# A change to a kernel

A Trainium2 kernel in raw Bass. Each change is traced through the code before it is run; then its result is given, and at the end why.

## The inputs

From the reference program:

~~~python
kernel_name = 'mk_adj_preln_d4_adj_r2_f3cd3f'
~~~

The reference program's inputs, by name, type and shape:

~~~text
x: float32 [2048, 512]
adj: float32 [2048, 2048]
L0_gnn_W_seq: float32 [512, 512]
L0_gnn_a1: float32 [32]
L0_gnn_a2: float32 [32]
L0_gnn_W_out: float32 [512, 512]
L0_gnn_b_out: float32 [512]
L1_gnn_W1: float32 [512, 64]
L1_gnn_W2: float32 [64, 64]
L1_gnn_W3: float32 [512, 64]
L1_gnn_U1_0: float32 [512, 512]
L1_gnn_U1_1: float32 [512, 512]
L1_gnn_U2_0: float32 [512, 512]
L1_gnn_U2_1: float32 [512, 512]
L1_gnn_gamma: float32 [512]
L1_gnn_beta: float32 [512]
L2_gnn_W: float32 [8, 512, 64]
L2_gnn_a1: float32 [8, 64]
L2_gnn_a2: float32 [8, 64]
L2_gnn_W1: float32 [256, 512]
L2_gnn_b1: float32 [256]
L2_gnn_W2: float32 [128, 256]
L2_gnn_b2: float32 [128]
L2_gnn_W3: float32 [256, 128]
L2_gnn_b3: float32 [256]
L2_gnn_W4: float32 [512, 256]
L2_gnn_b4: float32 [512]
L3_gnn_W_q: float32 [512, 512]
L3_gnn_b_q: float32 [512]
L3_gnn_W_k: float32 [512, 512]
L3_gnn_b_k: float32 [512]
L3_gnn_W_v: float32 [512, 512]
L3_gnn_b_v: float32 [512]
~~~

## The kernel

This version passes the check below. Parts that the changes do not touch are left out, as marked.

~~~python
from contextlib import ExitStack
import numpy as np
import concourse.bass as bass
from concourse import mybir
F32 = mybir.dt.float32
BF16 = mybir.dt.bfloat16
ALU = mybir.AluOpType
ACT = mybir.ActivationFunctionType
AX = mybir.AxisListType
N = 2048
D = 512
P = 128
NT = N // P
KC = D // P
PARTS = 3
EPS = 1e-5
class Link:
    def __init__(self, eng, sem, base=0):
        self.eng, self.sem, self.base, self.k = eng, sem, base, 0
    def __call__(self, ins):
        self.k += 1
        ins.then_inc(self.sem, 1)
        self.eng.wait_ge(self.sem, self.base + self.k)
# ... lines 24 to 33 left out
def cols(t, width):
    return bass.ds(t * width, width)
class Program:
# ... lines 37 to 50 left out
    def sb(self, name, shape, dt=F32):
        return self.ctx.enter_context(self.nc.sbuf_tensor(f"{name}_{self.n}", shape, dt))
    def ps(self, name, shape, dt=F32):
        return self.ctx.enter_context(self.nc.psum_tensor(f"{name}_{self.n}", shape, dt))
    def sem(self, name):
        sem = self.nc.alloc_semaphore(f"{name}_{self.n}")
        if not name.rstrip("01").endswith("stored"):
            self.sems.append(sem)
        return sem
    def passed(self, eng):
        eng.sem_inc(self.ticks, 1)
    def block(self):
        return self.ctx.enter_context(self.nc.Block())
# ... lines 64 to 67 left out
        block = pr.block()
# ... lines 69 to 79 left out
def transpose_adjacency(pr, c, adj, adjT_dram):
    nc = pr.nc
    adjT = c["adjT"]
    with pr.stage():
        raw = [pr.sb(f"raw{u}", [P, N]) for u in range(2)]
        cast = [pr.sb(f"cast{u}", [P, N], BF16) for u in range(2)]
        turned = [pr.ps(f"turned{u}", [P, NT, P], BF16) for u in range(2)]
        loaded = [pr.sem(f"loaded{u}") for u in range(2)]
        cast_done = pr.sem("cast_done")
        turn_done = pr.sem("turn_done")
        kept = pr.sem("kept")
        stored = pr.sem("stored")
        block = pr.block()
# ... lines 93 to 104 left out
        def _(dve):
            dve.sem_inc(cast_done, 2)
            with dve.Fori(0, NT // 2) as i:
                for u in range(2):
                    dve.wait_ge(loaded[u], 16 * i + 16)
                    dve.wait_ge(turn_done, 2 * i + u + 1)
                    nc.vector.tensor_copy(cast[u][:], raw[u][:]).then_inc(cast_done, 1)
# ... lines 112 to 122 left out
        def _(act):
            act.sem_inc(kept, 2)
            with act.Fori(0, NT // 2) as i:
                for u in range(2):
                    act.wait_ge(turn_done, 2 * i + u + 3)
                    nc.scalar.copy(adjT[:, :, cols(2 * i + u, P)], turned[u][:]).then_inc(kept, 1)
def reload_adjacency(pr, c, adjT_dram):
    with pr.stage():
        loaded = pr.sem("loaded")
        block = pr.block()
        @block.sync
# ... lines 134 to 139 stand in the diff
    x = [pr.sb(f"x{u}", [P, D]) for u in range(2)]
    h = [pr.sb(f"h{u}", [P, D]) for u in range(2)]
# ... lines 142 to 149 left out
    turn_done, hT_done = pr.sem("turn_done"), pr.sem("hT_done")
    order = pr.sem("order")
    def load(sp):
        for u in range(2):
            sp.dma_start(x[u][:], x_dram[cols(u, P), :]).then_inc(x_loaded[u], 16)
        with sp.Fori(1, NT // 2) as i:
            for u in range(2):
                sp.wait_ge(h_done, 2 * i + u + 1)
                sp.dma_start(x[u][:], x_dram[cols(2 * i + u, P), :]).then_inc(x_loaded[u], 16)
    def dve_step(dve, i, u, h_used, h_stored=None):
        link = Link(dve, order, (2 * i + u) * 4)
# ... lines 161 to 190 left out
def heads_project(pr, c, x_dram, w, a1, a2, seq_dram, scores, H, DH):
    nc = pr.nc
    with pr.stage():
        f = norm_and_turn(pr, c, x_dram)
        wsb = pr.sb("w", [P, KC, D])
        arow = pr.sb("arow", [P, 2, D])
        seq = [pr.sb(f"seq{u}", [P, D]) for u in range(2)]
        prod = [pr.sb(f"prod{v}", [P, H, DH]) for v in range(2)]
        proj = [pr.ps(f"proj{u}", [P, D]) for u in range(2)]
        w_loaded, a_loaded = pr.sem("w_loaded"), pr.sem("a_loaded")
        proj_done, seq_done, scored = pr.sem("proj_done"), pr.sem("seq_done"), pr.sem("scored")
        stored = [pr.sem(f"stored{u}") for u in range(2)]
        order = pr.sem("order_scores")
        block = pr.block()
        @block.sync
        def _(sp):
            sp.dma_start(wsb[:], w.rearrange("(k p) n -> p k n", p=P)).then_inc(w_loaded, 16)
            for v, a in enumerate((a1, a2)):
                sp.dma_start(arow[:, v, :], a.broadcast_to([P, D])).then_inc(a_loaded, 16)
            f["load"](sp)
        @block.gpsimd
        def _(pool):
            with pool.Fori(0, NT // 2) as i:
                for u in range(2):
                    pool.wait_ge(seq_done, 2 * i + u + 3)
                    pool.dma_start(seq_dram[cols(2 * i + u, P), :], seq[u][:]).then_inc(stored[u], 16)
            for u in range(2):
                pool.wait_ge(stored[u], 16 * (NT // 2))
# ... lines 219 to 241 left out
            pe.sem_inc(f["turn_done"], 2)
# ... lines 243 to 254 left out
        def _(act):
# ... lines 256 to 260 left out
            def copy_out(i, u):
                t = 2 * i + u
                act.wait_ge(proj_done, t + 3)
                act.wait_ge(scored, t + 1)
# ... lines 265 to 270 stand in the diff
        top = pr.sb("top", [P, H])
        top_all = pr.sb("top_all", [P, H])
# ... lines 273 to 275 left out
        order, top_done, all_done = pr.sem("order"), pr.sem("top_done"), pr.sem("all_done")
        turn_done, rows_done, stored = pr.sem("turn_done"), pr.sem("rows_done"), pr.sem("stored")
        a, b = scores[:, 0], scores[:, 1]
        wide = top_all[:].unsqueeze(1).broadcast_to([P, NT, H])
        block = pr.block()
        @block.vector
        def _(dve):
# ... lines 283 to 288 stand in the diff
            link(nc.vector.tensor_tensor(work[1][:], a, wide, ALU.add))
            link(nc.vector.tensor_scalar(work[2][:], work[1][:], 0.0, None, ALU.min))
            link(nc.vector.tensor_scalar(work[1][:], work[1][:], 0.0, None, ALU.max))
        @block.gpsimd
        def _(pool):
            pool.wait_ge(top_done, 1)
            nc.gpsimd.partition_all_reduce(top_all[:], top[:], P, bass.bass_isa.ReduceOp.max).then_inc(all_done, 1)
        @block.tensor
        def _(pe):
            for t in range(NT):
                ins = nc.tensor.transpose(turned[:, t, :], scores[:, 0, t, :], c["id32"][:])
            ins.then_inc(turn_done, 1)
# ... lines 301 to 310 left out
        def _(sp):
            sp.wait_ge(rows_done, 1)
            sp.dma_start(arow_dram[0:H, :], rows[:]).then_inc(stored, 16)
            sp.wait_ge(stored, 16)
def heads_attend(pr, c, fac, seq_dram, arow_dram, hid_dram, H, DH, g, HG):
    nc = pr.nc
    adjT = c["adjT"]
    W = DH + 1
    CG = HG * DH
    per = 512 // (2 * W)
    banks = -(-NT // per)
    h0 = g * HG
# ... lines 323 to 381 stand in the diff
            total = [t0, t1]
            total_done, T_done = pr.sem("total_done"), pr.sem("T_done")
            with nc.Block() as block:
# ... lines 385 to 397 left out
                def _(act):
                    act.sem_inc(T_done, 2)
                    with act.Fori(0, NT // 2) as i:
# ... lines 401 to 407 stand in the diff
        q = pr.sb("q", [P, NT, W])
# ... lines 409 to 465 stand in the diff
                    for m in range(NM):
                        j = NM * jq + m
                        pe.wait_ge(mask_done, h * NT + j + 1)
                        for t in range(NT):
                            for p in range(PARTS):
                                ins = nc.tensor.matmul(acc[t // per][:, t % per].rearrange("p v w -> p (v w)"),
                                                       M[m][:, t * P:(t + 1) * P],
                                                       R[:, bass.ds(j, 1), p, cols(h, 2 * W)].rearrange("p t w -> p (t w)"),
# ... lines 474 to 490 stand in the diff
            for buf, src, sem in sp_loads:
                eng.dma_start(buf[u][:], src(u)).then_inc(sem[u], 16)
        with eng.Fori(1, NT // 2) as i:
            for u in range(2):
                for s in freed:
                    eng.wait_ge(s, 2 * i + u + 1)
                for buf, src, sem in sp_loads:
                    eng.dma_start(buf[u][:], src(2 * i + u)).then_inc(sem[u], 16)
# ... lines 499 to 503 left out
        hid, x, y, low, e = ([pr.sb(f"{n}{u}", [P, D]) for u in range(2)] for n in ("hid", "x", "y", "low", "e"))
# ... lines 505 to 509 left out
        turn_done, hT_done, prod_done, low_done, e_done, out_done, order, order2 = (
            pr.sem(n) for n in ("turn_done", "hT_done", "prod_done", "low_done", "e_done", "out_done", "order", "order_sum"))
        block = pr.block()
        @block.sync
        def _(sp):
            sp.dma_start(wsb[:], w.rearrange("(k p) n -> p k n", p=P)).then_inc(w_loaded, 16)
            sp.dma_start(bsb[:], brow.broadcast_to([P, D])).then_inc(w_loaded, 16)
            tile_loads(pr, [(hid, lambda t: hid_dram[cols(t, P), :], hid_loaded),
                            (x, lambda t: x_dram[cols(t, P), :], x_loaded)])(sp, [out_done])
        @block.gpsimd
        def _(pool):
            with pool.Fori(0, NT // 2) as i:
                for u in range(2):
                    pool.wait_ge(out_done, 2 * i + u + 3)
                    pool.dma_start(out_dram[cols(2 * i + u, P), :], y[u][:]).then_inc(stored[u], 16)
            for u in range(2):
                pool.wait_ge(stored[u], 16 * (NT // 2))
# ... lines 527 to 584 left out
def features_keys(pr, c, x_dram, h_dram, w1, w2, w3, QW, K):
    nc = pr.nc
    with pr.stage():
        f = norm_and_turn(pr, c, x_dram)
        w1s, w3s, w2s = pr.sb("w1", [P, KC, 64]), pr.sb("w3", [P, KC, 64]), pr.sb("w2", [64, 64])
# ... lines 590 to 595 left out
        block = pr.block()
        @block.sync
        def _(sp):
            sp.dma_start(w1s[:], w1.rearrange("(k p) n -> p k n", p=P)).then_inc(w_loaded, 16)
            sp.dma_start(w3s[:], w3.rearrange("(k p) n -> p k n", p=P)).then_inc(w_loaded, 16)
            sp.dma_start(w2s[:], w2).then_inc(w_loaded, 16)
            f["load"](sp)
        @block.gpsimd
        def _(pool):
            with pool.Fori(0, NT // 2) as i:
                for u in range(2):
                    pool.wait_ge(f["h_done"], 2 * i + u + 3)
                    pool.dma_start(h_dram[cols(2 * i + u, P), :], f["h"][u][:]).then_inc(stored[u], 16)
            for u in range(2):
                pool.wait_ge(stored[u], 16 * (NT // 2))
        @block.vector
        def _(dve):
            dve.sem_inc(f["h_done"], 2)
            with dve.Fori(0, NT // 2) as i:
                for u in range(2):
                    f["dve_step"](dve, i, u, [f["turn_done"]], stored)
        @block.tensor
        def _(pe):
            pe.sem_inc(f["turn_done"], 2)
# ... lines 620 to 635 left out
        def _(act):
# ... lines 637 to 640 left out
            def copy_out(i, u):
                t = 2 * i + u
                act.wait_ge(kq_done, t + 3)
                nc.scalar.copy(qT[:], kq[:, 1, :]).then_inc(q_done, 1)
                nc.scalar.copy(K[:, cols(t, P)], kq[:, 0, :])
                act.wait_ge(qw_done, t + 1)
                nc.scalar.copy(QW[:, cols(t, P)], qw[:]).then_inc(copied, 1)
            one_ahead(act, front, copy_out)
def walk(pr, c, s, xf_dram, xf_new, z_dram, z_new, u1):
    nc = pr.nc
# ... lines 651 to 686 stand in the diff
        inv = [pr.sb(f"inv{u}", [P, 1]) for u in range(2)]
        acc = [pr.ps(f"acc{u}", [P, D]) for u in range(2)]
# ... lines 689 to 694 left out
        acc_done, new_done, turn_done, nT_done, prod_done, z_done, order = (
            pr.sem(n) for n in ("acc_done", "new_done", "turn_done", "nT_done", "prod_done", "z_done", "order_walk"))
        block = pr.block()
        @block.sync
        def _(sp):
            sp.dma_start(usb[:], u1.rearrange("(k p) n -> p k n", p=P)).then_inc(u_loaded, 16)
            tile_loads(pr, [(xf, lambda t: xf_dram[cols(t, P), :], xf_loaded),
                            (z, lambda t: z_dram[cols(t, P), :], z_loaded)])(sp, [new_done, z_done])
# ... lines 703 to 758 left out
        def _(dve):
            dve.sem_inc(new_done, 2)
            dve.sem_inc(z_done, 2)
            with dve.Fori(0, NT // 2) as i:
                for u in range(2):
# ... lines 764 to 772 left out
                    nc.vector.tensor_scalar(new[u][:], new[u][:], inv[u][:, 0:1], None, ALU.mult).then_inc(new_done, 1)
                    dve.wait_ge(prod_done, t + 3)
                    dve.wait_ge(z_loaded[u], 16 * i + 16)
# ... lines 776 to 785 stand in the diff
    with pr.stage():
# ... lines 787 to 791 left out
        usb = pr.sb("u2", [P, KC, D])
        w1s, w3s, w2s = pr.sb("w1", [P, KC, 64]), pr.sb("w3", [P, KC, 64]), pr.sb("w2", [64, 64])
# ... lines 794 to 796 left out
        mx, nmx, S, goal, lo, th, F, hit, kept, low_sum, unres, thr = (
            pr.sb(n, [P, G]) for n in ("mx", "nmx", "S", "goal", "lo", "th", "F", "hit", "kept", "low_sum", "unres", "thr"))
        inv = [pr.sb(f"inv{u}", [P, G]) for u in range(2)]
        top8, sum8a, sum8b, in8 = (pr.sb(n, [P, G, 8]) for n in ("top8", "sum8a", "sum8b", "in8"))
        flag, flagT = pr.sb("flag", [P, 32]), pr.sb("flagT", [P, 32])
        flag1, flag4 = pr.sb("flag1", [P, 1]), pr.sb("flag4", [1, 4])
        flagi = pr.sb("flagi", [1, 1], mybir.dt.int32)
# ... lines 804 to 807 left out
        o = pr.ps("o", [P, D])
# ... lines 809 to 818 stand in the diff
        def in_groups(eng, ahead, behind):
# ... lines 820 to 961 left out
        def _(dve):
            def halve(Ev, k, link):
                link(nc.vector.tensor_scalar(th[:], lo[:], ratio[:, bass.ds(k, 1)], None, ALU.mult))
                for u in range(G):
                    ins = nc.vector.scalar_tensor_tensor(out=junk[u], in0=Ev[:, u, :], scalar=th[:, u:u + 1],
                                                         in1=Ev[:, u, :], op0=ALU.is_ge, op1=ALU.mult,
                                                         accum_out=F[:, u:u + 1])
                link(ins)
# ... lines 970 to 977 stand in the diff
                                                        accum_out=low_sum[:, u:u + 1]))
                    pr.passed(dve)
# ... lines 980 to 989 left out
                link(nc.vector.tensor_copy(unres[:].unsqueeze(2), in8[:, :, 7:8]))
                link(nc.vector.tensor_scalar(in8[:, :, 0:7], in8[:, :, 0:7], -4.0, 4.0, ALU.mult, ALU.add))
# ... lines 992 to 999 stand in the diff
                for u in range(G):
                    t = G * g + u
                    dve.wait_ge(logits_kept, t + 1)
                    link(nc.vector.tensor_reduce(mx[:, u:u + 1], Ev[:, u, :], AX.X, ALU.max))
                    nc.vector.tensor_scalar(nmx[:, u:u + 1], mx[:, u:u + 1], -1.0, None, ALU.mult).then_inc(max_done, 1)
                dve.wait_ge(exp_done, G * (g + 1))
# ... lines 1006 to 1034 stand in the diff
                                                         in1=Ev[:, u, :], op0=ALU.is_ge, op1=ALU.mult,
                                                         accum_out=kept[:, u:u + 1]).then_inc(masked, 1)
                dve.wait_ge(masked, G * (g + 1))
                nc.vector.reciprocal(inv[v][:], kept[:]).then_inc(inv_done, 1)
                dve.wait_ge(inv_done, g + 1)
                link.k += 1
                dve.sem_inc(order, 1)
# ... lines 1042 to 1055 left out
        r_loaded, mv_done, std_done, out_done, order, order2 = (
            pr.sem(n) for n in ("r_loaded", "mv_done", "std_done", "out_done", "order", "order_stats"))
        block = pr.block()
        @block.sync
        def _(sp):
            sp.dma_start(rows[:, 0, :], gamma.broadcast_to([P, D])).then_inc(r_loaded, 16)
            sp.dma_start(rows[:, 1, :], beta.broadcast_to([P, D])).then_inc(r_loaded, 16)
            tile_loads(pr, [(z, lambda t: z_dram[cols(t, P), :], z_loaded),
                            (x, lambda t: x_dram[cols(t, P), :], x_loaded)])(sp, [out_done])
# ... lines 1065 to 1073 left out
        def _(act):
            with act.Fori(0, NT // 2) as i:
                for u in range(2):
                    act.wait_ge(mv_done, 2 * i + u + 1)
                    nc.scalar.activation(std[u][:], mv[u][:, 1:2], ACT.Sqrt, bias=c["eps"][:, 0:1]).then_inc(std_done, 1)
# ... lines 1079 to 1103 left out
        w1s, w2s, w3s, w4s = (pr.sb("w1", [P, KC, 256]), pr.sb("w2", [P, 2, 128]), pr.sb("w3", [P, 256]),
                              pr.sb("w4", [P, 2, D]))
        b1s, b2s, b3s, b4s = pr.sb("b1", [P, 2]), pr.sb("b2", [P, 1]), pr.sb("b3", [P, 2]), pr.sb("b4", [P, D])
        hid, x, low, e, y = ([pr.sb(f"{n}{u}", [P, D]) for u in range(2)] for n in ("hid", "x", "low", "e", "y"))
# ... lines 1108 to 1113 left out
        low_done, e_done, elu_done, turn_done, hT_done, out_done, order, order2 = (
            pr.sem(n) for n in ("low_done", "e_done", "elu_done", "turn_done", "hT_done", "out_done", "order", "order_sum"))
        l_done = [pr.sem(f"l{k}_done") for k in range(1, 5)]
        r_done = [pr.sem(f"r{k}_done") for k in range(1, 4)]
        block = pr.block()
# ... lines 1119 to 1218 left out
        block = pr.block()
# ... lines 1220 to 1246 left out
            pe.sem_inc(f["turn_done"], 2)
# ... lines 1248 to 1292 left out
        mx, nmx, S, inv = ([pr.sb(f"{n}{u}", [P, 1]) for u in range(2)] for n in ("mx", "nmx", "S", "inv"))
# ... lines 1294 to 1296 left out
        q_loaded, a_loaded, x_loaded, stored = ([pr.sem(f"{n}{u}") for u in range(2)]
                                                for n in ("q_loaded", "a_loaded", "x_loaded", "stored"))
        z_done, z_read, max_done, exp_done, turn_done, quad_done, pv_done, out_done, order, order2 = (
            pr.sem(n) for n in ("z_done", "z_read", "max_done", "exp_done", "turn_done", "quad_done", "pv_done",
                                "out_done", "order", "order_result"))
        block = pr.block()
        @block.sync
        def _(sp):
            tile_loads(pr, [(qT, lambda t: q_dram[cols(t, P), :].rearrange("p (k n) -> p k n", n=P), q_loaded),
                            (a, lambda t: adj[cols(t, P), :], a_loaded),
                            (x, lambda t: x_dram[cols(t, P), :], x_loaded)])(sp, [z_done, out_done])
# ... lines 1308 to 1405 left out
    ins = {"x": a["x"], "adj": a["adj"]}
# ... lines 1407 to 1429 left out
def build(nc, ins, out, stop=99):
    pr = Program(nc)
    root = ExitStack()
    with root:
        def sb(name, shape, dt=F32):
            return root.enter_context(nc.sbuf_tensor(name, shape, dt))
        def dram(name, shape=(N, D), dt=F32):
            return nc.dram_tensor(name, list(shape), dt, kind="Internal").ap()
        c = dict(id32=sb("id32", [P, P]), id16=sb("id16", [P, P], BF16), ones16=sb("ones16", [P, 2], BF16),
                 zero16=sb("zero16", [P, 512], BF16), eps=sb("eps", [P, 1]))
        adjT_dram = dram("adjT_dram", [N, N], BF16)
        seq_dram, hid_dram = dram("seq_dram"), dram("hid_dram")
        arow_dram = dram("arow_dram", [16, N])
# ... lines 1443 to 1453 stand in the diff
                    heads_attend(pr, c, fac, seq_dram, arow_dram, hid_dram, H, DH, g, H // groups)
        with nc.sbuf_tensor("adjT", [P, NT, N], BF16) as adjT:
# ... lines 1456 to 1459 left out
            if stop == 0:
                return
# ... lines 1462 to 1475 stand in the diff
        with nc.sbuf_tensor("adjT2", [P, NT, N], BF16) as adjT:
            c["adjT"] = adjT
# ... lines 1478 to 1482 left out
        with nc.sbuf_tensor("kT", [P, KC, N], F32) as kT, nc.sbuf_tensor("V", [P, NT, D], F32) as V:
# ... lines 1484 to 1490 left out
    ins = {k[3:]: nc.dram_tensor(k, v.shape, mybir.dt.from_np(v.dtype), kind="ExternalInput").ap()
           for k, v in arrays.items()}
# ... lines 1493 to 1496 left out
~~~

## The check

Each version is built for the chip and then run in the instruction-level simulator with its race detector on. The run must end, and the outputs must be finite and agree with the reference within bounds. A version can fail by a data race, a semaphore race, a deadlock, NaN or inf, wrong values, a read of memory that it has not written, or a refusal by the build. The simulator fills memory that was never written with NaN and refuses most reads of bytes that still belong to an earlier tile.

## Change 1, to the kernel above

~~~diff
--- before.py
+++ after.py
@@ -134,6 +134,14 @@
         def _(sp):
             sp.dma_start(c["adjT"][:], adjT_dram.rearrange("(t p) n -> p t n", p=P)).then_inc(loaded, 16)
             sp.wait_ge(loaded, 16)
+def carry(pr, dst, src):
+    with pr.stage():
+        carried = pr.sem("carried_stored")
+        block = pr.block()
+        @block.sync
+        def _(sp):
+            sp.dma_start(dst, src).then_inc(carried, 16)
+            sp.wait_ge(carried, 16)
 def norm_and_turn(pr, c, x_dram, h_dram=None):
     nc = pr.nc
     f = {}
@@ -265,6 +273,7 @@
                 act.wait_ge(stored[u], 16 * i)
                 nc.scalar.copy(seq[u][:], proj[u][:]).then_inc(seq_done, 1)
             one_ahead(act, front, copy_out)
+STEEP = 2.0 ** 60
 def heads_factors(pr, c, scores, fac, arow_dram, H):
     nc = pr.nc
     with pr.stage():
@@ -283,6 +292,7 @@
             link = Link(dve, order)
             nc.vector.tensor_reduce(top[:], b.rearrange("p t h -> p h t"), AX.X, ALU.max).then_inc(top_done, 1)
             nc.vector.tensor_scalar(fac[:, 4], b, -1.0, None, ALU.mult)
+            nc.vector.tensor_scalar(fac[:, 5], b, STEEP, None, ALU.mult)
             dve.wait_ge(all_done, 1)
             nc.vector.tensor_tensor(work[0][:], b, wide, ALU.subtract).then_inc(order, 1)
             link.k += 1
@@ -323,59 +333,51 @@
     with pr.stage():
         R = pr.sb("R", [P, NT, PARTS, HG * 2 * W], BF16)
         T = pr.sb("T", [P, NT, HG, W])
-        hid = pr.sb("hid", [P, NT, HG, DH])
-        with pr.nc.sbuf_tensor(f"split0_{pr.n}", [P, HG, 2, W], F32) as r0, \
-                pr.nc.sbuf_tensor(f"split1_{pr.n}", [P, HG, 2, W], F32) as r1, \
-                pr.nc.sbuf_tensor(f"seq0_{pr.n}", [P, HG, DH], F32) as s0, \
-                pr.nc.sbuf_tensor(f"seq1_{pr.n}", [P, HG, DH], F32) as s1:
-            rest, seq = [r0, r1], [s0, s1]
-            loaded = [pr.sem(f"loaded{u}") for u in range(2)]
-            order, hi_done, split_done = pr.sem("order"), pr.sem("hi_done"), pr.sem("split_done")
+        with ExitStack() as split:
+            rest = [split.enter_context(nc.sbuf_tensor(f"split{b}_{pr.n}", [P, HG, 2, W], F32)) for b in range(4)]
+            seq = [split.enter_context(nc.sbuf_tensor(f"seq{b}_{pr.n}", [P, HG, DH], F32)) for b in range(4)]
+            loaded, rest_done, hi_done = ([pr.sem(f"{n}{b}") for b in range(4)] for n in ("loaded", "rest_done", "hi_done"))
+            STEPS = 1 + PARTS
             with nc.Block() as block:
                 @block.sync
                 def _(sp):
-                    for u in range(2):
-                        sp.dma_start(seq[u][:], seq_dram[cols(u, P), g * CG:(g + 1) * CG]
-                                     .rearrange("p (h d) -> p h d", d=DH)).then_inc(loaded[u], 16)
-                    with sp.Fori(1, NT // 2) as i:
-                        for u in range(2):
-                            sp.wait_ge(split_done, 2 * i + u + 1)
-                            sp.dma_start(seq[u][:], seq_dram[cols(2 * i + u, P), g * CG:(g + 1) * CG]
-                                         .rearrange("p (h d) -> p h d", d=DH)).then_inc(loaded[u], 16)
+                    def load(i, b):
+                        sp.dma_start(seq[b][:], seq_dram[cols(4 * i + b, P), g * CG:(g + 1) * CG]
+                                     .rearrange("p (h d) -> p h d", d=DH)).then_inc(loaded[b], 16)
+                    for b in range(4):
+                        load(0, b)
+                    with sp.Fori(1, NT // 4) as i:
+                        for b in range(4):
+                            sp.wait_ge(rest_done[b], (i - 1) * STEPS + 2)
+                            load(i, b)
                 @block.vector
                 def _(dve):
-                    dve.sem_inc(split_done, 2)
-                    with dve.Fori(0, NT // 2) as i:
-                        for u in range(2):
-                            t = 2 * i + u
-                            dve.wait_ge(loaded[u], 16 * i + 16)
-                            dve.wait_ge(hi_done, (t + 1) * PARTS)
-                            link = Link(dve, order, t * (3 + PARTS))
-                            for v in range(2):
-                                factor = fac[:, v, t, h0:h0 + HG].unsqueeze(2)
-                                nc.vector.tensor_tensor(rest[u][:, :, v, 0:DH], seq[u][:],
-                                                        factor.broadcast_to([P, HG, DH]), ALU.mult).then_inc(order, 1)
-                                ins = nc.vector.tensor_copy(rest[u][:, :, v, DH:W], factor)
-                                if v == 0:
-                                    ins.then_inc(order, 1)
-                            link.k = 3
-                            link(ins)
+                    with dve.Fori(0, NT // 4) as i:
+                        for pair in ((0, 1), (2, 3)):
+                            for b in pair:
+                                t = 4 * i + b
+                                dve.wait_ge(loaded[b], 16 * i + 16)
+                                dve.wait_ge(hi_done[b], i * PARTS)
+                                factor = fac[:, 0:2, t, h0:h0 + HG].rearrange("p v h -> p h v").unsqueeze(3)
+                                nc.vector.tensor_tensor(rest[b][:, :, :, 0:DH],
+                                                        seq[b][:].unsqueeze(2).broadcast_to([P, HG, 2, DH]),
+                                                        factor.broadcast_to([P, HG, 2, DH]), ALU.mult).then_inc(rest_done[b], 1)
+                                nc.vector.tensor_copy(rest[b][:, :, :, DH:W], factor).then_inc(rest_done[b], 1)
                             for p in range(1, PARTS):
-                                dve.wait_ge(hi_done, (t + 2) * PARTS + p)
-                                link(nc.vector.tensor_tensor(rest[u][:].rearrange("p h v w -> p (h v w)"),
-                                                             rest[u][:].rearrange("p h v w -> p (h v w)"),
-                                                             R[:, t, p - 1, :], ALU.subtract))
-                            dve.sem_inc(split_done, 1)
+                                for b in pair:
+                                    dve.wait_ge(hi_done[b], i * PARTS + p)
+                                    nc.vector.tensor_tensor(rest[b][:].rearrange("p h v w -> p (h v w)"),
+                                                            rest[b][:].rearrange("p h v w -> p (h v w)"),
+                                                            R[:, 4 * i + b, p - 1, :], ALU.subtract).then_inc(rest_done[b], 1)
                 @block.scalar
                 def _(act):
-                    act.sem_inc(hi_done, 2 * PARTS)
-                    with act.Fori(0, NT // 2) as i:
-                        for u in range(2):
-                            t = 2 * i + u
+                    with act.Fori(0, NT // 4) as i:
+                        for pair in ((0, 1), (2, 3)):
                             for p in range(PARTS):
-                                act.wait_ge(order, t * (3 + PARTS) + 4 + p)
-                                nc.scalar.copy(R[:, t, p, :], rest[u][:].rearrange("p h v w -> p (h v w)")) \
-                                    .then_inc(hi_done, 1)
+                                for b in pair:
+                                    act.wait_ge(rest_done[b], i * STEPS + 2 + p)
+                                    nc.scalar.copy(R[:, 4 * i + b, p, :], rest[b][:].rearrange("p h v w -> p (h v w)")) \
+                                        .then_inc(hi_done[b], 1)
         R5 = R[:].rearrange("p t s (h v w) -> p t s h v w", v=2, w=W)
         with nc.psum_tensor(f"total0_{pr.n}", [P, HG * W], F32) as t0, \
                 nc.psum_tensor(f"total1_{pr.n}", [P, HG * W], F32) as t1:
@@ -401,7 +403,9 @@
                         for u in range(2):
                             act.wait_ge(total_done, 2 * i + u + 1)
                             nc.scalar.copy(T[:, 2 * i + u].rearrange("p h w -> p (h w)"), total[u][:]).then_inc(T_done, 1)
-        NM = 4
+        NM = 8
+        BY_ACT = [j for j in range(NT) if j % 4 != 3]
+        LEAD = 4
         arow = [pr.sb(f"arow{u}", [P, N]) for u in range(2)]
         M = [pr.sb(f"M{m}", [P, N], BF16) for m in range(NM)]
         S = pr.sb("S", [P, NT, 2, W])
@@ -409,57 +413,85 @@
         den = pr.sb("den", [P, NT, 1])
         acc = [pr.ps(f"acc{k}", [P, per, 2, W]) for k in range(banks)]
         a_loaded = [pr.sem(f"a_loaded{u}") for u in range(2)]
-        mask_done, mask_used = pr.sem("mask_done"), pr.sem("mask_used")
+        raw_done, mask_done, mask_used = pr.sem("raw_done"), pr.sem("mask_done"), pr.sem("mask_used")
         sums_done, sums_read, mixed = pr.sem("sums_done"), pr.sem("sums_read"), pr.sem("mixed")
         order = pr.sem("order_mix")
         block = pr.block()
         hid_stored = pr.sem("hid_stored")
+        def in_heads(eng, start, rest, end):
+            start(0, 0)
+            with eng.Fori(0, HG // 2 - 1) as i:
+                rest(2 * i, 0)
+                start(2 * i + 1, 1)
+                end(2 * i)
+                rest(2 * i + 1, 1)
+                start(2 * i + 2, 0)
+                end(2 * i + 1)
+            rest(HG - 2, 0)
+            start(HG - 1, 1)
+            end(HG - 2)
+            rest(HG - 1, 1)
+            end(HG - 1)
+        def loads_of(h, u):
+            return 8 * h + 16 - 8 * u
         @block.sync
         def _(sp):
             for u in range(2):
                 sp.dma_start(arow[u][:], arow_dram[h0 + u:h0 + u + 1, :].broadcast_to([P, N])).then_inc(a_loaded[u], 16)
-            with sp.Fori(1, HG // 2) as i:
-                for u in range(2):
-                    sp.wait_ge(mask_done, (2 * i + u - 1) * NT)
-                    sp.dma_start(arow[u][:], arow_dram[bass.ds(h0 + 2 * i + u, 1), :].broadcast_to([P, N])) \
+            def store(h):
+                sp.wait_ge(mixed, h + 1)
+                sp.dma_start(hid_dram.rearrange("(t p) n -> p t n", p=P)[:, :, cols(h + h0, DH)],
+                             T[:, :, bass.ds(h, 1), 0:DH].rearrange("p t h w -> p t (h w)")).then_inc(hid_stored, 16)
+            with sp.Fori(0, HG // 2 - 1) as i:
+                for u in range(2):
+                    h = 2 * i + u
+                    sp.wait_ge(mask_done, (h + 1) * NT)
+                    sp.dma_start(arow[u][:], arow_dram[bass.ds(h + h0 + 2, 1), :].broadcast_to([P, N])) \
                         .then_inc(a_loaded[u], 16)
-            sp.wait_ge(mixed, HG)
-            sp.dma_start(hid_dram.rearrange("(t p) n -> p t n", p=P)[:, :, g * CG:(g + 1) * CG],
-                         hid[:].rearrange("p t h d -> p t (h d)")).then_inc(hid_stored, 16)
-            sp.wait_ge(hid_stored, 16)
+                    store(h)
+            store(HG - 2)
+            store(HG - 1)
+            sp.wait_ge(hid_stored, 16 * HG)
         @block.vector
         def _(dve):
-            with dve.Fori(0, HG // 2) as i:
-                for u in range(2):
-                    h = 2 * i + u
-                    dve.wait_ge(a_loaded[u], 16 * i + 16)
-                    for j in range(NT):
+            def masks(h, u, js):
+                for j in js:
+                    if j in BY_ACT:
+                        dve.wait_ge(raw_done, h * len(BY_ACT) + BY_ACT.index(j) + 1)
+                        ins = nc.vector.tensor_tensor(M[j % NM][:], M[j % NM][:], adjT[:, j, :], ALU.min)
+                    else:
                         dve.wait_ge(mask_used, h * NT + j + 1)
-                        nc.vector.scalar_tensor_tensor(out=M[j % NM][:], in0=arow[u][:],
-                                                       scalar=fac[:, 4, j, bass.ds(h0 + h, 1)],
-                                                       in1=adjT[:, j, :], op0=ALU.is_gt, op1=ALU.mult) \
-                            .then_inc(mask_done, 1)
-                    dve.wait_ge(sums_read, (h + 1) * banks)
-                    link = Link(dve, order, h * 5)
-                    link(nc.vector.tensor_tensor(q[:], T[:, :, bass.ds(h, 1), :].rearrange("p t h w -> p t (h w)"),
-                                                 S[:, :, 1, :], ALU.subtract))
-                    nc.vector.tensor_tensor(q[:], q[:], fac[:, 3, :, bass.ds(h0 + h, 1)].broadcast_to([P, NT, W]),
-                                            ALU.mult).then_inc(order, 1)
-                    link.k += 1
-                    link(nc.vector.tensor_tensor(S[:, :, 0, :], S[:, :, 0, :],
-                                                 fac[:, 2, :, bass.ds(h0 + h, 1)].broadcast_to([P, NT, W]), ALU.mult))
-                    link(nc.vector.tensor_tensor(q[:], q[:], S[:, :, 0, :], ALU.add))
-                    link(nc.vector.reciprocal(den[:], q[:, :, DH:W]))
-                    nc.vector.tensor_tensor(hid[:, :, bass.ds(h, 1), :].rearrange("p t h d -> p t (h d)"),
-                                            q[:, :, 0:DH], den[:].broadcast_to([P, NT, DH]), ALU.mult) \
-                        .then_inc(mixed, 1)
-                    dve.wait_ge(mixed, h + 1)
+                        ins = nc.vector.scalar_tensor_tensor(out=M[j % NM][:], in0=arow[u][:],
+                                                             scalar=fac[:, 4, j, bass.ds(h0 + h, 1)],
+                                                             in1=adjT[:, j, :], op0=ALU.is_gt, op1=ALU.mult)
+                    ins.then_inc(mask_done, 1)
+            def start(h, u):
+                dve.wait_ge(a_loaded[u], loads_of(h, u))
+                masks(h, u, range(LEAD))
+            def rest(h, u):
+                masks(h, u, range(LEAD, NT))
+            def mix(h):
+                dve.wait_ge(sums_read, (h + 2) * banks)
+                link = Link(dve, order, h * 5)
+                Th = T[:, :, bass.ds(h, 1), :].rearrange("p t h w -> p t (h w)")
+                link(nc.vector.tensor_tensor(q[:], Th, S[:, :, 1, :], ALU.subtract))
+                nc.vector.tensor_tensor(q[:], q[:], fac[:, 3, :, bass.ds(h0 + h, 1)].broadcast_to([P, NT, W]),
+                                        ALU.mult).then_inc(order, 1)
+                link.k += 1
+                link(nc.vector.tensor_tensor(S[:, :, 0, :], S[:, :, 0, :],
+                                             fac[:, 2, :, bass.ds(h0 + h, 1)].broadcast_to([P, NT, W]), ALU.mult))
+                link(nc.vector.tensor_tensor(q[:], q[:], S[:, :, 0, :], ALU.add))
+                link(nc.vector.reciprocal(den[:], q[:, :, DH:W]))
+                nc.vector.tensor_tensor(Th[:, :, 0:DH], q[:, :, 0:DH], den[:].broadcast_to([P, NT, DH]), ALU.mult) \
+                    .then_inc(mixed, 1)
+                dve.wait_ge(mixed, h + 1)
+            in_heads(dve, start, rest, mix)
         @block.tensor
         def _(pe):
             pe.sem_inc(mask_used, NM)
             with pe.Fori(0, HG) as h:
-                pe.wait_ge(sums_read, h * banks)
                 for k in range(banks):
+                    pe.wait_ge(sums_read, h * banks + k + 1)
                     nc.tensor.matmul(acc[k][:].rearrange("p i v w -> p (i v w)"), c["zero16"][:, 0:P],
                                      c["zero16"][:, 0:per * 2 * W], start=True, stop=False, skip_group_check=True)
                 with pe.Fori(0, NT // NM) as jq:
@@ -474,17 +506,30 @@
                                                        start=False, stop=False, skip_group_check=True)
                         ins.then_inc(mask_used, 1)
                 for k in range(banks):
-                    ins = nc.tensor.matmul(acc[k][:].rearrange("p i v w -> p (i v w)"), c["zero16"][:, 0:P],
-                                           c["zero16"][:, 0:per * 2 * W], start=False, stop=True, skip_group_check=True)
-                ins.then_inc(sums_done, 1)
+                    nc.tensor.matmul(acc[k][:].rearrange("p i v w -> p (i v w)"), c["zero16"][:, 0:P],
+                                     c["zero16"][:, 0:per * 2 * W], start=False, stop=True,
+                                     skip_group_check=True).then_inc(sums_done, 1)
         @block.scalar
         def _(act):
-            with act.Fori(0, HG) as h:
-                act.wait_ge(sums_done, h + 1)
+            def raw(h, u, js):
+                for j in js:
+                    if j in BY_ACT:
+                        act.wait_ge(mask_used, h * NT + j + 1)
+                        nc.scalar.activation(M[j % NM][:], arow[u][:], ACT.Relu,
+                                             bias=fac[:, 5, j, bass.ds(h0 + h, 1)], scale=STEEP).then_inc(raw_done, 1)
+            def start(h, u):
+                act.wait_ge(a_loaded[u], loads_of(h, u))
+                raw(h, u, range(LEAD))
+            def rest(h, u):
+                raw(h, u, range(LEAD, NT))
+            def copy_sums(h):
                 act.wait_ge(mixed, h)
                 for k in range(banks):
                     n = min(per, NT - k * per)
+                    act.wait_ge(sums_done, h * banks + k + 1)
                     nc.scalar.copy(S[:, k * per:k * per + n], acc[k][:, 0:n]).then_inc(sums_read, 1)
+            act.sem_inc(sums_read, banks)
+            in_heads(act, start, rest, copy_sums)
 def tile_loads(pr, sp_loads):
     def run(eng, freed):
         for u in range(2):
@@ -651,36 +696,38 @@
     adjT = c["adjT"]
     with pr.stage():
         XP = pr.sb("XP", [P, NT, PARTS, D], BF16)
-        with nc.sbuf_tensor(f"rest0_{pr.n}", [P, D], F32) as r0, nc.sbuf_tensor(f"rest1_{pr.n}", [P, D], F32) as r1:
-            rest = [r0, r1]
-            loaded = [pr.sem(f"loaded{u}") for u in range(2)]
-            order, cast_done, split_done = pr.sem("order"), pr.sem("cast_done"), pr.sem("split_done")
+        with ExitStack() as split:
+            rest = [split.enter_context(nc.sbuf_tensor(f"rest{b}_{pr.n}", [P, D], F32)) for b in range(4)]
+            loaded, rest_done, cast_done = ([pr.sem(f"{n}{b}") for b in range(4)] for n in ("loaded", "rest_done", "cast_done"))
             with nc.Block() as block:
                 @block.sync
                 def _(sp):
-                    tile_loads(pr, [(rest, lambda t: xf_dram[cols(t, P), :], loaded)])(sp, [split_done])
+                    for b in range(4):
+                        sp.dma_start(rest[b][:], xf_dram[cols(b, P), :]).then_inc(loaded[b], 16)
+                    with sp.Fori(1, NT // 4) as i:
+                        for b in range(4):
+                            sp.wait_ge(cast_done[b], i * PARTS)
+                            sp.dma_start(rest[b][:], xf_dram[cols(4 * i + b, P), :]).then_inc(loaded[b], 16)
                 @block.vector
                 def _(dve):
-                    with dve.Fori(0, NT // 2) as i:
-                        for u in range(2):
-                            t = 2 * i + u
-                            dve.wait_ge(loaded[u], 16 * i + 16)
+                    with dve.Fori(0, NT // 4) as i:
+                        for pair in ((0, 1), (2, 3)):
                             for p in range(1, PARTS):
-                                dve.wait_ge(cast_done, t * (PARTS - 1) + p)
-                                nc.vector.tensor_tensor(rest[u][:], rest[u][:], XP[:, t, p - 1, :], ALU.subtract) \
-                                    .then_inc(order, 1)
+                                for b in pair:
+                                    dve.wait_ge(cast_done[b], i * PARTS + p)
+                                    nc.vector.tensor_tensor(rest[b][:], rest[b][:], XP[:, 4 * i + b, p - 1, :],
+                                                            ALU.subtract).then_inc(rest_done[b], 1)
                 @block.scalar
                 def _(act):
-                    act.sem_inc(split_done, 2)
-                    with act.Fori(0, NT // 2) as i:
-                        for u in range(2):
-                            t = 2 * i + u
-                            act.wait_ge(loaded[u], 16 * i + 16)
+                    with act.Fori(0, NT // 4) as i:
+                        for pair in ((0, 1), (2, 3)):
                             for p in range(PARTS):
-                                if p:
-                                    act.wait_ge(order, t * (PARTS - 1) + p)
-                                nc.scalar.copy(XP[:, t, p, :], rest[u][:]) \
-                                    .then_inc(cast_done if p < PARTS - 1 else split_done, 1)
+                                for b in pair:
+                                    if p:
+                                        act.wait_ge(rest_done[b], i * (PARTS - 1) + p)
+                                    else:
+                                        act.wait_ge(loaded[b], 16 * i + 16)
+                                    nc.scalar.copy(XP[:, 4 * i + b, p, :], rest[b][:]).then_inc(cast_done[b], 1)
         usb = pr.sb("u1", [P, KC, D])
         xf, z, new, zo = ([pr.sb(f"{n}{u}", [P, D]) for u in range(2)] for n in ("xf", "z", "new", "zo"))
         nT = [pr.sb(f"nT{u}", [P, KC, P]) for u in range(2)]
@@ -776,10 +823,9 @@
                     dve.wait_ge(z_stored[u], 16 * i)
                     nc.vector.tensor_tensor(zo[u][:], prod[:], z[u][:], ALU.add).then_inc(z_done, 1)
 P_TOP = 0.9
-FIRST = 13
 ALL = 24
 WIDTH = 9.94
-def top_attention(pr, c, last, xa_dram, xa_new, z_dram, z_new, u2, QW, K, w1, w2, w3, QWn, Kn):
+def top_attention(pr, c, first, last, xa_dram, xa_new, z_dram, z_new, u2, QW, K, w1, w2, w3, QWn, Kn):
     nc = pr.nc
     G = 4
     NG = NT // G
@@ -809,10 +855,10 @@
         y = pr.ps("y", [P, D])
         w_loaded, x_loaded, steps_set = pr.sem("w_loaded"), pr.sem("x_loaded"), pr.sem("steps_set")
         z_loaded, n_stored, z_stored = ([pr.sem(f"{n}{u}") for u in range(2)] for n in ("z_loaded", "n_stored", "z_stored"))
-        (qs_done, logits_done, logits_kept, max_done, exp_done, masked, inv_done, order, order2, order3, turn_done, quad_done,
+        (qs_done, logits_done, logits_kept, max_done, exp_done, masked, inv_done, order, order2, order3, order4, turn_done, quad_done,
          pv_done, new_done, y_done, ys_done, z_done, kq_done, q_done, qw_done, copied) = (pr.sem(n) for n in (
              "qs_done", "logits_done", "logits_kept", "max_done", "exp_done", "masked", "inv_done", "order_group",
-             "order_rounds", "order_rest", "turn_done", "quad_done", "pv_done", "new_done", "y_done", "ys_done", "z_done",
+             "order_rounds", "order_next8", "order_rest", "turn_done", "quad_done", "pv_done", "new_done", "y_done", "ys_done", "z_done",
              "kq_done", "q_done", "qw_done", "copied"))
         QUADS = NT // 4 + 1
         block = pr.block()
@@ -970,8 +1016,9 @@
                 link(nc.vector.tensor_tensor(hit[:], F[:], goal[:], ALU.is_ge))
                 link(nc.vector.tensor_tensor(hit[:], hit[:], th[:], ALU.mult))
                 link(nc.vector.tensor_tensor(lo[:], lo[:], hit[:], ALU.max))
-            def single_out(Ev, halvings, link):
-                link(nc.vector.tensor_scalar(th[:], lo[:], float(np.exp(WIDTH / 2 ** halvings)) * (1 + 1e-6), None, ALU.mult))
+            def bracket_end(halvings):
+                return nc.vector.tensor_scalar(th[:], lo[:], float(np.exp(WIDTH / 2 ** halvings)) * (1 + 1e-6), None, ALU.mult)
+            def single_out(Ev, link):
                 for u in range(G):
                     link(nc.vector.scalar_tensor_tensor(out=below[u % 2][:], in0=Ev[:, u, :], scalar=th[:, u:u + 1],
                                                         in1=Ev[:, u, :], op0=ALU.is_lt, op1=ALU.mult,
@@ -992,8 +1039,20 @@
                 link(nc.vector.tensor_tensor(sum8b[:, :, 1:8], in8[:, :, 0:7], top8[:, :, 1:8], ALU.max))
                 link(nc.vector.tensor_copy(sum8b[:, :, 0:1], top8[:, :, 0:1]))
                 link(nc.vector.tensor_reduce(thr[:], sum8b[:], AX.X, ALU.min))
-            HALVE, SINGLE = 5, 23
-            BODY = G + 2 + SINGLE + 8 + 1
+                link(nc.vector.tensor_scalar(F[:], F[:], 0.0, None, ALU.is_le))
+                link(nc.vector.tensor_tensor(F[:], F[:], th[:], ALU.mult))
+                link(nc.vector.tensor_tensor(thr[:], thr[:], F[:], ALU.max))
+            def any_unresolved(link):
+                link(nc.vector.tensor_reduce(flag[:, 0:1], unres[:], AX.X, ALU.max))
+                link(nc.vector.transpose(flagT[:], flag[:]))
+                link(nc.vector.tensor_reduce(flag1[:], flagT[:], AX.X, ALU.max))
+                for q in range(4):
+                    link(nc.vector.tensor_copy(flag4[0:1, q:q + 1], flag1[32 * q:32 * q + 1, :]))
+                link(nc.vector.tensor_reduce(flagi[:], flag4[:], AX.X, ALU.max))
+                pr.passed(dve)
+                return dve.value_load(flagi[0:1, 0:1], min_val=0, max_val=1) > 0
+            HALVE, SINGLE, ANY = 5, 25, 8
+            BODY = G + 3 + SINGLE + ANY + 1
             def search(g, v):
                 Ev = E[v]
                 link = Link(dve, order, g * BODY)
@@ -1006,29 +1065,32 @@
                 link(nc.vector.memset(lo[:], float(np.exp(-WIDTH))))
                 link(nc.vector.tensor_scalar(goal[:], S[:], P_TOP, None, ALU.mult))
                 pr.passed(dve)
-                with dve.Fori(0, FIRST) as k:
-                    inner = Link(dve, order2, (g * FIRST + k) * HALVE)
+                with dve.Fori(0, first) as k:
+                    inner = Link(dve, order2, (g * first + k) * HALVE)
                     halve(Ev, k, inner)
                     assert inner.k == HALVE
+                link(bracket_end(first))
                 n = link.k
-                single_out(Ev, FIRST, link)
+                single_out(Ev, link)
                 assert link.k - n == SINGLE, link.k - n
-                link(nc.vector.tensor_reduce(flag[:, 0:1], unres[:], AX.X, ALU.max))
-                link(nc.vector.transpose(flagT[:], flag[:]))
-                link(nc.vector.tensor_reduce(flag1[:], flagT[:], AX.X, ALU.max))
-                for q in range(4):
-                    link(nc.vector.tensor_copy(flag4[0:1, q:q + 1], flag1[32 * q:32 * q + 1, :]))
-                link(nc.vector.tensor_reduce(flagi[:], flag4[:], AX.X, ALU.max))
-                pr.passed(dve)
-                with dve.If(dve.value_load(flagi[0:1, 0:1], min_val=0, max_val=1) > 0):
-                    with dve.Fori(FIRST, ALL) as k:
-                        inner = Link(dve, order3, (k - FIRST) * HALVE)
-                        halve(Ev, k, inner)
-                    inner = Link(dve, order3, (ALL - FIRST) * HALVE)
-                    single_out(Ev, ALL, inner)
-                    inner(nc.vector.tensor_tensor(hit[:], lo[:], thr[:], ALU.subtract))
-                    inner(nc.vector.tensor_tensor(hit[:], hit[:], unres[:], ALU.mult))
-                    inner(nc.vector.tensor_tensor(thr[:], thr[:], hit[:], ALU.add))
+                with dve.If(any_unresolved(link)):
+                    inner = Link(dve, order3)
+                    inner(nc.vector.tensor_tensor(hit[:].unsqueeze(2), top8[:, :, 7:8], unres[:].unsqueeze(2), ALU.mult))
+                    inner(nc.vector.tensor_scalar(unres[:], unres[:], -1.0, 1.0, ALU.mult, ALU.add))
+                    inner(nc.vector.tensor_tensor(th[:], th[:], unres[:], ALU.mult))
+                    inner(nc.vector.tensor_tensor(th[:], th[:], hit[:], ALU.max))
+                    single_out(Ev, inner)
+                    with dve.If(any_unresolved(inner)):
+                        with dve.Fori(first, ALL) as k:
+                            halve(Ev, k, Link(dve, order4, (k - first) * HALVE))
+                        rest = Link(dve, order4, (ALL - first) * HALVE)
+                        rest(bracket_end(ALL))
+                        single_out(Ev, rest)
+                        rest(nc.vector.tensor_tensor(hit[:], lo[:], unres[:], ALU.mult))
+                        rest(nc.vector.tensor_scalar(unres[:], unres[:], -1.0, 1.0, ALU.mult, ALU.add))
+                        rest(nc.vector.tensor_tensor(thr[:], thr[:], unres[:], ALU.mult))
+                        rest(nc.vector.tensor_tensor(thr[:], thr[:], hit[:], ALU.max))
+                        dve.sem_clear(order4)
                     dve.sem_clear(order3)
                 for u in range(G):
                     ins = nc.vector.scalar_tensor_tensor(out=Ev[:, u, :], in0=Ev[:, u, :], scalar=thr[:, u:u + 1],
@@ -1443,11 +1505,11 @@
         x1, x2, x3 = dram("x1"), dram("x2"), dram("x3")
         h_dram, xf1, xf2, xa1, xa2 = (dram(n) for n in ("h_dram", "xf1", "xf2", "xa1", "xa2"))
         z1, z2, z3, z4 = (dram(n) for n in ("z1", "z2", "z3", "z4"))
-        q_dram = dram("q_dram")
+        q_dram, keys_dram = dram("q_dram"), dram("keys_dram", [64, 2 * N])
         constants(pr, c)
         def heads_layer(x, w, a1, a2, H, DH, groups):
             with nc.sbuf_tensor(f"scores_{pr.n}", [P, 2, NT, H], F32) as scores, \
-                    nc.sbuf_tensor(f"fac_{pr.n}", [P, 5, NT, H], F32) as fac:
+                    nc.sbuf_tensor(f"fac_{pr.n}", [P, 6, NT, H], F32) as fac:
                 heads_project(pr, c, x, w, a1, a2, seq_dram, scores, H, DH)
                 heads_factors(pr, c, scores, fac, arow_dram, H)
                 for g in range(groups):
@@ -1462,14 +1524,15 @@
             w = [ins[f"l1_{n}"] for n in ("W1", "W2", "W3")]
             with nc.sbuf_tensor("keys", [64, 2, N], F32) as ks:
                 features_keys(pr, c, x1, h_dram, *w, ks[:, 0], ks[:, 1])
+                carry(pr, keys_dram, ks[:].rearrange("p v n -> p (v n)"))
             walk(pr, c, 0, h_dram, xf1, h_dram, z1, ins["l1_U1_0"])
             walk(pr, c, 1, xf1, xf2, z1, z2, ins["l1_U1_1"])
             if stop == 1:
                 return
         with nc.sbuf_tensor("keys2", [64, 4, N], F32) as ks:
-            features_keys(pr, c, x1, h_dram, *w, ks[:, 0], ks[:, 1])
-            top_attention(pr, c, False, h_dram, xa1, z2, z3, ins["l1_U2_0"], ks[:, 0], ks[:, 1], *w, ks[:, 2], ks[:, 3])
-            top_attention(pr, c, True, xa1, xa2, z3, z4, ins["l1_U2_1"], ks[:, 2], ks[:, 3], *w, None, None)
+            carry(pr, ks[:, 0:2, :].rearrange("p v n -> p (v n)"), keys_dram)
+            top_attention(pr, c, 8, False, h_dram, xa1, z2, z3, ins["l1_U2_0"], ks[:, 0], ks[:, 1], *w, ks[:, 2], ks[:, 3])
+            top_attention(pr, c, 10, True, xa1, xa2, z3, z4, ins["l1_U2_1"], ks[:, 2], ks[:, 3], *w, None, None)
         norm_add(pr, c, z4, x1, x2, ins["gamma"], ins["beta"])
         if stop == 2:
             return
~~~

### Trace

1. The diff, hunk by hunk.
   - `carry`: one DMA, semaphore `carried_stored`.
   - `STEEP` and `fac[:, 5]`.
   - `heads_attend` split: four `rest`/`seq` buffers, semaphores `loaded`, `rest_done`, `hi_done` per buffer.
   - Masks: `NM = 8`, `BY_ACT`, `raw_done`, `in_heads`, `loads_of`; `hid` goes and results land in `T`; per-head stores; per-bank `sums_done`/`sums_read`.
   - `walk` split: four `rest` buffers.
   - `top_attention`: `first`, `order4`, `bracket_end`, three more instructions in `single_out`, nested `If`, new `SINGLE`/`BODY`.
   - `build`: `keys_dram`, `fac` with 6 planes, `carry` replaces the second `features_keys`.

2. `carry`. The first call stores `ks` [64, 2*N] to `keys_dram` [64, 2*N] after `features_keys` has written both planes. It waits 16, the full increment. The second call fills `ks[:, 0:2, :]` of `keys2` and waits 16 before attention reads planes 0 and 1. The order QW, K is kept. `h_dram` is still the first call's output: both walks write `xf1`, `xf2`, `z1`, `z2`. Every moved read has a writer.

3. `fac[:, 5]` is b times 2^60, exact in fp32, written next to `fac[:, 4]` in a stage that ends before `heads_attend`. Plane 5 exists with size 6.

4. Head split, buffer b, i = 0. DVE waits `loaded[b]` 16 and `hi_done[b]` 0, then increments `rest_done[b]` to 1 and 2. ACT p=0 waits 2 and makes `hi_done[b]` 1. DVE p=1 waits 1 and subtracts, giving 3; ACT waits 3; DVE p=2 waits 2, giving 4; ACT waits 4, giving `hi_done` 3. `STEPS` = 4 agrees. At i = 1 DVE waits 3 and ACT waits 6; at i = 3 DVE waits 9 and ACT p=2 waits 16.
   Could the reload overwrite `seq[b]` early? At i=1 it waits `rest_done[b]` 2, after the only reader of `seq`. Does a subtract read `rest` unordered after DVE's own writes? ACT's copy waited for both writes and DVE waits for that copy, so the round trip closes the same-engine hazard. Pair order is the same on both engines, so no cycle.

5. Shapes there: `factor` is [P, HG, 2, 1], broadcast to [P, HG, 2, DH]; `seq` is broadcast to the same shape. That is three free dimensions, and the Trainium skill (DVE: scalar operands) describes this instruction's layout as three 3-D patterns. All operands are SBUF fp32. Partition steps are in dim 0. Legal.

6. Mask ring. Global mask n = 16h+j uses buffer n % 8. PE starts `mask_used` at 8 and has 8+n+1 after consuming n. The writer waits n+1, which means n-8 is consumed: n=8 waits 9, n=15 waits 16, head 1 j=0 waits 17. `BY_ACT` has 12 entries; DVE waits `raw_done` 12h+index+1, so j=14 in head 0 waits 12 and j=0 in head 1 waits 13. The min in place follows both the ACT write and, through it, PE's release. PE waits 16h+j+1 on `mask_done`, two trips of 8.

7. Mask value. Relu of 2^60(arow+b) is 0 for a non-positive sum and at least 1 for any ordinary positive fp32 difference; the scale is a power of two. Values near 2^64 fit bf16. Min with adjT then gives the adjacency value or 0, as the product did. ACT reads fp32 SBUF and writes bf16 SBUF, legal, with a [P,1] bias.

8. `arow` loads. `loads_of(0,0)`=16, `(1,1)`=16, `(2,0)`=32, `(3,1)`=32: right. The reload for h+2 waits `mask_done` 16(h+1). ACT's reads of `arow` for h precede those masks through `raw_done`, and DVE's direct reads complete with them. ACT's start(h+1) reads the other slot. Closed for both readers.

9. Sums. ACT raises `sums_read` by `banks` first. PE opens bank k of head h at `h*banks+k+1`, meaning copy (h-1, k) is complete. DVE waits `(h+2)*banks`, all copies of h. ACT copies bank k at `sums_done` `h*banks+k+1`, and `mixed` h protects S. Can PE and ACT meet in one PSUM bank? While ACT copies k, PE closes k+1 or opens a lower k already copied. With DH 64, an acc is 1560 bytes and cannot share a 2 KiB bank with a second one if matmul outputs stay within a bank. No collision follows.

10. Deadlock question. DVE and ACT both run start 0, rest 0, start 1, end 0. Start 1 needs head 0's masks 8 to 11 consumed, all issued in rest 0. Copy 0 then needs only masks finished in rest 0; mix 0 needs copy 0. Sync's store(h) needs mix(h), which comes before rest(h+1); the load for h+3 then waits masks of h+1, and start(h+3) comes only after rest(h+2). No cycle. The last stores are HG-2 and HG-1.

11. `T` reuse. The first link completes the read of head h's `T`, later links are waited, then the product writes `Th[:, :, 0:DH]`; `order` takes 5 per head. The store waits `mixed` h+1. Later heads write other columns. The final wait is 16*HG, the sum of all stores, so no intermediate count is trusted.

12. Space. M grows 16384 bytes. With HG 4 and DH 64 `hid` releases 16384 as well, and fac adds 512. A rough sum (adjT 65536, R 49920, M 32768, T 16640, arow 16384, S 8320, q 4160, fac 3072, small rest) is about 200 KB against about 212,800. HG itself is in left-out lines.

13. `walk` split. `cast_done[b]` rises 3 per trip and `rest_done[b]` 2. i=1: sync waits 3, ACT p=0 waits loaded 32, DVE p=1 waits 4, ACT p=1 waits 3, p=2 waits 4. The third cast follows the second subtract, so the reload after three casts is safe.

14. `top_attention` counts. `single_out` loses one link and gains three: 23-1+3=25. `BODY` has two setup links plus the bracket, so G+3. ANY is reduce, transpose, reduce, four copies, reduce = 8. `order2` uses `g*first+k`. `order3` and `order4` are named in matching positions, and every increment of them is followed by a wait before its clear.

15. Search values. Unresolved rows take the eighth value as new `th`, resolved rows keep theirs; `top8`, `unres` and `th` are each written and waited before use. With ties at the eighth value, F<=0 selects `th`. That reading needs F to be the remaining need, set in lines 980 to 989, left out. The third level halves from untouched `lo` to `ALL` and repeats `single_out`, so few first rounds cost time only. The final blend picks `lo` or `thr` by `unres`.

16. Weighing: nothing traced breaks. The riskiest new access is the in-place min on M shared by ACT, DVE and PE, closed by `act.wait_ge(mask_used, h * NT + j + 1)` with the `raw_done` wait. The remaining risk is F's hidden meaning and the group sizes. The forecast is a pass.

Verdict before the run: it passes the check (chance of passing: 82 in 100).

### Result

The version passed the check.

## Why change 1 passed

A near version deadlocked:

~~~text
DeadlockException: Deadlock detected!
simulate(): machine quiescent with 8 timeline(s) still parked — deadlock:
  Core 0: PE waits for ACT, ACT waits for PE.
  The program has branches, so an instruction said to be still to come may never run.
  Core 0: PE is stuck at I-1890 (Matmult, kernel.py:495): sums_read_5 (Sem150) is 0 and must be >= 1. ACT I-2664 (TensorCopy, kernel.py:530) would add 1, but comes 28 instructions after I-18949, where ACT is stuck; 11 more instructions would add to it.
[cut]
~~~

From that version to this one:

~~~diff
--- before.py
+++ after.py
@@ -472,5 +472,5 @@
                 masks(h, u, range(LEAD, NT))
             def mix(h):
-                dve.wait_ge(sums_read, (h + 1) * banks)
+                dve.wait_ge(sums_read, (h + 2) * banks)
                 link = Link(dve, order, h * 5)
                 Th = T[:, :, bass.ds(h, 1), :].rearrange("p t h w -> p t (h w)")
@@ -492,5 +492,5 @@
             with pe.Fori(0, HG) as h:
                 for k in range(banks):
-                    pe.wait_ge(sums_read, h * banks + k)
+                    pe.wait_ge(sums_read, h * banks + k + 1)
                     nc.tensor.matmul(acc[k][:].rearrange("p i v w -> p (i v w)"), c["zero16"][:, 0:P],
                                      c["zero16"][:, 0:per * 2 * W], start=True, stop=False, skip_group_check=True)
@@ -529,4 +529,5 @@
                     act.wait_ge(sums_done, h * banks + k + 1)
                     nc.scalar.copy(S[:, k * per:k * per + n], acc[k][:, 0:n]).then_inc(sums_read, 1)
+            act.sem_inc(sums_read, banks)
             in_heads(act, start, rest, copy_sums)
 def tile_loads(pr, sp_loads):
~~~

The easiest place to break is the opening of the accumulators in head 0, before any sum has been copied. PE waits `pe.wait_ge(sums_read, h * banks + k + 1)`, so bank k of head 0 needs k+1. ACT's copy needs `sums_done`, which PE raises only at the end of the head, so those counts cannot come from a copy. `act.sem_inc(sums_read, banks)`, placed before `in_heads(act, ...)`, supplies them: the last bank needs exactly `banks`. For head 1, bank k needs banks+k+1, which is the copy of the same bank in head 0. DVE's `(h + 2) * banks` counts the same offset.

The near version has no such increment and waits `h * banks + k`. Bank 0 of head 0 waits 0 and passes; bank 1 waits 1. The message shows that: `sums_read_5` is 0 and must be at least 1. ACT's copy would add it, but ACT is stuck earlier. Likely it stands at mask j=8, where `act.wait_ge(mask_used, h * NT + j + 1)` needs 9 while `mask_used` is 8, because PE has consumed nothing. The rule comes from the code's counts and the message: a first-trip wait for more than 0 needs an increment that does not depend on what the waiter does after that wait.

On a chip. No chip run of this version is shown, and a pass in the simulator leaves that open.

The trace in hindsight. The forecast was right. Step 9 decided it: it names ACT's initial raise by `banks`, PE's threshold and DVE's. It does not write out head 0, where bank k needs k+1 and `banks` is available, and step 10's cycle check passes over PE's opening wait. Steps 9 and 12 guess DH 64 and step 12 guesses HG 4; the message's one plus 11 further increments over four printed `copy_sums` calls suggests `banks` 3 in the stuck stage, so likely DH 32 and 1848 bytes per `acc`, still under 2 KiB. Step 15 rests on left-out lines for F, and step 7 needs adjacency values of 0 or 1. The pass settles these for the tested inputs, and that the build finds space.

To carry over. When a buffer-free wait is split from one per head to one per bank, compute each bank's threshold in the first head and find the increment that meets it without the waiter's own later work; then shift every other wait on that semaphore by the same initial credit.
